# A change to a kernel

A Trainium2 kernel in Tile for eight cores. Each change is traced through the code before it is run; then its result is given, and at the end why.

## The inputs

From the reference program:

~~~python
kernel_name = 'mk_seq_postln_d1_jaxref_r8_3449e5'
~~~

The reference program's inputs, by name, type and shape, before any split over the cores:

~~~text
L0_attn_x: bfloat16 [2, 1024, 256]
L0_attn_Wq: bfloat16 [256, 256]
L0_attn_Wk: bfloat16 [256, 64]
L0_attn_Wv: bfloat16 [256, 64]
L0_attn_Wo: bfloat16 [256, 256]
L0_ffn_router_w: bfloat16 [8, 256]
L0_ffn_gate_up_proj: bfloat16 [8, 256, 1024]
L0_ffn_down_proj: bfloat16 [8, 512, 256]
L0_ffn_shared_gate_w: bfloat16 [256, 512]
L0_ffn_shared_up_w: bfloat16 [256, 512]
L0_ffn_shared_down_w: bfloat16 [512, 256]
~~~

## The kernel

This version passes the check below.

~~~python
import numpy as np
import concourse.bass as bass
import concourse.tile as tile
from concourse import mybir
BF = mybir.dt.bfloat16
F32 = mybir.dt.float32
U32 = mybir.dt.uint32
OP = mybir.AluOpType
AF = mybir.ActivationFunctionType
AX = mybir.AxisListType
ET = mybir.EngineType
SLOPES = [2.0 ** (-0.5 * (i + 1)) for i in range(4)]
NBLK = [2, 2, 3, 3]
STEPS = [(0, 0), (1, 0), (2, 0), (3, 0), (0, 1), (1, 1), (2, 1), (3, 1), (2, 2), (3, 2)]
CAP = 64
def input_shard_spec():
    return {"L0_attn_x": ("core_a", None, None)}
def _consts():
    c = np.zeros((8, 128, 16), np.float32)
    p = np.arange(128, dtype=np.float64)
    for i, (g, d) in enumerate(STEPS):
        c[:, :, i] = (SLOPES[g] * (p - 64 - 128 * d)).astype(np.float32)
    c[:, :, 10] = (np.arange(8) % 4 != 0).astype(np.float32)[:, None]
    c[:, :, 11] = 1e-5
    return c
def kernel(tc, ins, outs):
    nc = tc.nc
    x = ins["L0_attn_x"]
    out = outs[0]
    V, S, G, T = nc.vector, nc.scalar, nc.gpsimd, nc.tensor
    cdram = nc.inline_tensor(_consts(), name="kconst")
    with tc.sbuf_pool(name="sb", bufs=1) as P, tc.sbuf_pool(name="wk", bufs=3) as W, tc.psum_pool(
        name="pss", bufs=2
    ) as PS, tc.psum_pool(name="pso", bufs=2) as PO, tc.psum_pool(name="psm", bufs=2) as PM, tc.manual_schedule(
        engines={ET.PE, ET.Activation, ET.DVE, ET.Pool, ET.SP}
    ):
        wq = P.tile([128, 2, 256], BF, name="wq")
        wk = P.tile([128, 2, 64], BF, name="wk")
        wv = P.tile([128, 2, 64], BF, name="wv")
        wo = P.tile([128, 2, 256], BF, name="wo")
        rw = P.tile([8, 256], BF, name="rw")
        sgw = P.tile([128, 2, 512], BF, name="sgw")
        suw = P.tile([128, 2, 512], BF, name="suw")
        sdw = P.tile([128, 4, 256], BF, name="sdw")
        gu = P.tile([128, 8, 2, 1024], BF, name="gu")
        dn = P.tile([128, 8, 4, 256], BF, name="dn")
        xo = P.tile([128, 2, 256], BF, name="xo")
        xh = P.tile([128, 2, 256], BF, name="xh")
        cst = P.tile([128, 16], F32, name="cst")
        kn = lambda ap: ap.rearrange("(n p) d -> p n d", p=128)
        nc.scalar.dma_start(out=wq[:], in_=kn(ins["L0_attn_Wq"]))
        nc.scalar.dma_start(out=wk[:], in_=kn(ins["L0_attn_Wk"]))
        nc.scalar.dma_start(out=wv[:], in_=kn(ins["L0_attn_Wv"]))
        S.preload_act_table_set("natural_log_exp_and_others")
        pid_sp = nc.sync.partition_id()
        r_sp = nc.sync.snap(pid_sp % 4)
        nc.sync.dma_start(out=xo[:], in_=kn(x[0, bass.ds(r_sp * 256, 256), :]))
        nc.sync.dma_start(out=xh[:], in_=kn(x[0, bass.ds(((r_sp + 3) % 4) * 256, 256), :]))
        nc.sync.dma_start(out=cst[:], in_=cdram[bass.ds(pid_sp, 1)].rearrange("o p f -> (o p) f"))
        nc.sync.dma_start(out=wo[:], in_=kn(ins["L0_attn_Wo"]))
        nc.sync.dma_start(out=rw[:], in_=ins["L0_ffn_router_w"][:, :])
        nc.sync.dma_start(out=sgw[:], in_=kn(ins["L0_ffn_shared_gate_w"]))
        nc.sync.dma_start(out=suw[:], in_=kn(ins["L0_ffn_shared_up_w"]))
        nc.sync.dma_start(out=sdw[:], in_=kn(ins["L0_ffn_shared_down_w"]))
        for e in range(8):
            nc.sync.dma_start(out=gu[:, e], in_=kn(ins["L0_ffn_gate_up_proj"][e]))
            nc.sync.dma_start(out=dn[:, e], in_=kn(ins["L0_ffn_down_proj"][e]))
        ident = P.tile([128, 128], BF, name="ident")
        tri = P.tile([128, 128], BF, name="tri")
        upx = P.tile([128, 128], BF, name="upx")
        onesb = P.tile([128, 128], BF, name="onesb")
        G.memset(onesb[:], 1.0)
        G.affine_select(out=ident[:], in_=onesb[:], pattern=[[-1, 128]], compare_op=OP.is_equal, fill=0.0, base=0, channel_multiplier=1)
        G.affine_select(out=tri[:], in_=onesb[:], pattern=[[1, 128]], compare_op=OP.is_ge, fill=0.0, base=0, channel_multiplier=-1)
        G.affine_select(out=upx[:], in_=onesb[:], pattern=[[1, 128]], compare_op=OP.is_gt, fill=0.0, base=0, channel_multiplier=-1)
        io512 = P.tile([128, 512], BF, name="io512")
        G.iota(io512[:], pattern=[[1, 512]], base=-256, channel_multiplier=0, allow_small_or_imprecise_dtypes=True)
        eoff = P.tile([128, 16], BF, name="eoff")
        G.iota(eoff[:], pattern=[[0, 2], [CAP, 8]], base=-256, channel_multiplier=0, allow_small_or_imprecise_dtypes=True)
        junk = P.tile([128, 512], BF, name="junk")
        wqp = P.tile([128, 2, 2, 4, 4, 32], BF, name="wqp")
        wkp = P.tile([128, 2, 2, 4, 32], BF, name="wkp")
        wva = P.tile([128, 2, 4, 17], BF, name="wva")
        xT = P.tile([128, 2, 512], BF, name="xT")
        V.memset(junk[:].bitcast(U32), 0)
        V.memset(wqp[:].rearrange("p l k j g d -> p (l k j g d)").bitcast(U32), 0)
        V.memset(wkp[:].rearrange("p l k g d -> p (l k g d)").bitcast(U32), 0)
        V.memset(wva[:], 0.0)
        def warm(n, w=512):
            jp = PM.tile([128, 512], F32, name="jp", tag="m")
            for _ in range(n):
                T.matmul(jp[:, 0:w], onesb[:], junk[:, 0:w], start=True, stop=True)
        warm(6)
        for k in range(2):
            wqv = wq[:, k, :].rearrange("p (g j d) -> p j g d", g=4, j=4)
            V.tensor_copy(wqp[:, 0, k, :, :, 0:16], wqv)
            V.tensor_copy(wqp[:, 1, k, :, 2:4, 0:16], wqv[:, :, 0:2])
            V.tensor_copy(wqp[:, 1, k, :, 0:2, 0:16], wqv[:, :, 2:4])
        wkv = wk[:].rearrange("p k (g d) -> p k g d", g=4)
        V.tensor_copy(wkp[:, 0, :, :, 0:16], wkv)
        V.tensor_copy(wkp[:, 1, :, 2:4, 0:16], wkv[:, :, 0:2])
        V.tensor_copy(wkp[:, 1, :, 0:2, 0:16], wkv[:, :, 2:4])
        V.tensor_copy(wva[:, :, :, 0:16], wv[:].rearrange("p k (g d) -> p k g d", g=4))
        for i, xx in enumerate((xo, xh)):
            tp = PO.tile([128, 2, 256], BF, name="tp", tag="o")
            for h in range(2):
                for n in range(2):
                    T.transpose(tp[:, h, n * 128 : n * 128 + 128], xx[:, n, h * 128 : h * 128 + 128], ident[:])
            (V.tensor_copy if i == 0 else S.copy)(xT[:, :, 256 - 256 * i : 512 - 256 * i], tp[:])
        kT = [P.tile([128, 384], BF, name=f"kT{t}") for t in range(2)]
        qT = [P.tile([128, 4, 128], BF, name=f"qT{t}") for t in range(2)]
        warm(1)
        for t in range(2):
            qps = PS.tile([128, 4, 128], F32, name="qps", tag="s")
            for j in range(4):
                for k in range(2):
                    T.matmul(qps[:, j, :], wqp[:, t, k, j].rearrange("p g d -> p (g d)"), xT[:, k, 256 + 128 * t : 384 + 128 * t], start=k == 0, stop=k == 1)
            (V.tensor_copy if t == 0 else S.copy)(qT[t][:], qps[:])
        for t in range(2):
            kps = PM.tile([128, 384], F32, name="kps", tag="m")
            for k in range(2):
                T.matmul(kps[:], wkp[:, t, k].rearrange("p g d -> p (g d)"), xT[:, k, 128 * t : 384 + 128 * t], start=k == 0, stop=k == 1)
            (V.tensor_copy if t == 0 else S.copy)(kT[t][:], kps[:])
        vps = PM.tile([128, 4, 4, 17], F32, name="vps", tag="m")
        va = P.tile([128, 4, 4, 17], BF, name="va")
        def v_proj():
            for b in range(4):
                for k in range(2):
                    T.matmul(vps[:, b].rearrange("p g d -> p (g d)"), xT[:, k, 128 * b : 128 * b + 128], wva[:, k].rearrange("p g d -> p (g d)"), start=k == 0, stop=k == 1)
            V.tensor_scalar(va[:, 0:2], vps[:, 0:2], cst[:, 10:11], None, OP.mult)
            V.tensor_copy(va[:, 2:4], vps[:, 2:4])
            V.tensor_copy(va[:, 0:2, :, 16:17], cst[:, 10:11, None, None].to_broadcast([128, 2, 4, 1]))
            V.memset(va[:, 2:4, :, 16:17], 1.0)
        o = [PO.tile([128, 16, 17], F32, name=f"o{t}", tag="o") for t in range(2)]
        first = [True, True]
        pts = {}
        def s_step(i):
            gi, d = STEPS[i]
            s = PS.tile([128, 2, 512], F32, name="s", tag="s")
            for t in range(2):
                st = 32 * ((gi + 2 * t) % 4)
                T.matmul(s[:, t, :], kT[t][st : st + 16, (2 - d) * 128 : (3 - d) * 128], qT[t][st : st + 16, :, :], start=True, stop=True)
            pt = W.tile([128, 2, 4, 128], BF, name="pt")
            S.activation(pt[:].rearrange("p t j q -> p (t j q)"), s[:].rearrange("p t c -> p (t c)"), AF.Exp, bias=cst[:, i : i + 1], scale=0.25)
            pts[i] = pt
        def mask(i):
            if STEPS[i][1] == 0:
                pv = pts[i][:].rearrange("p t j q -> p (t j) q")
                V.tensor_tensor(pv, pv, tri[:, None, :].to_broadcast([128, 8, 128]), OP.mult)
        def av_step(i):
            gi, d = STEPS[i]
            for t in range(2):
                for j in range(4):
                    T.matmul(o[t][:, 4 * gi + j, :], pts[i][:, t, j, :], va[:, 2 + t - d, gi, :], start=first[t], stop=i == 9, skip_group_check=True)
                    first[t] = False
        s_step(0)
        s_step(1)
        v_proj()
        rwT = P.tile([128, 2, 8], BF, name="rwT")
        rwc = P.tile([128, 2, 8], F32, name="rwc")
        rwp = P.tile([128, 2, 2, 8], BF, name="rwp")
        rtp = PM.tile([128, 2, 8], BF, name="rtp", tag="m")
        for k in range(2):
            T.transpose(rtp[:, k, :], rw[:, k * 128 : k * 128 + 128], ident[0:8, 0:8])
        V.tensor_copy(rwT[:], rtp[:])
        swp = PM.tile([128, 8], F32, name="swp", tag="m")
        for k in range(2):
            T.matmul(swp[:], onesb[:], rwT[:, k, :], start=k == 0, stop=k == 1)
        for k in range(2):
            V.scalar_tensor_tensor(rwc[:, k, :], swp[:], -1.0 / 256.0, rwT[:, k, :], OP.mult, OP.add)
        G.tensor_copy(rwp[:, 0], rwc[:])
        G.tensor_tensor(rwp[:, 1], rwc[:], rwp[:, 0], OP.subtract)
        for i in range(2, 10):
            mask(i - 2)
            s_step(i)
            av_step(i - 2)
            if i > 4:
                warm(1)
        mask(8)
        av_step(8)
        av_step(9)
        warm(2)
        yps = [PS.tile([128, 256], F32, name=f"yps{t}", tag="s") for t in range(2)]
        rhi = P.tile([128, 2, 2, 128], BF, name="rhi")
        rlo = P.tile([128, 2, 2, 128], BF, name="rlo")
        onT = []
        recs = []
        for t in range(2):
            rec = W.tile([128, 16], F32, name="rec")
            V.reciprocal(rec[:], o[t][:, :, 16])
            recs.append(rec)
        for t in range(2):
            on = W.tile([128, 16, 16], BF, name="on")
            V.tensor_tensor(on[:], o[t][:, :, 0:16], recs[t][:, :, None].to_broadcast([128, 16, 16]), OP.mult)
            otp = PM.tile([128, 2, 128], BF, name="otp", tag="m")
            onf = on[:].rearrange("p h d -> p (h d)")
            for k in range(2):
                T.transpose(otp[:, k, :], onf[:, k * 128 : k * 128 + 128], ident[:])
            oT = W.tile([128, 2, 128], BF, name="oT")
            S.copy(oT[:], otp[:])
            onT.append(oT)
        lg = PM.tile([128, 2, 8], F32, name="lg", tag="m")
        rTs = []
        for t in range(2):
            rT = PO.tile([128, 2, 128], F32, name="rT", tag="o")
            for h in range(2):
                T.matmul(rT[:, h, :], ident[:], xT[:, h, 256 + 128 * t : 384 + 128 * t], start=True, stop=False)
                for k in range(2):
                    T.matmul(rT[:, h, :], wo[:, k, h * 128 : h * 128 + 128], onT[t][:, k, :], start=False, stop=k == 1)
            S.copy(rhi[:, t], rT[:])
            V.tensor_tensor(rlo[:, t], rT[:], rhi[:, t], OP.subtract)
        for t in range(2):
            T.matmul(yps[t][:], ident[:], xo[:, t, :], start=True, stop=False)
            for k in range(2):
                T.matmul(yps[t][:], onT[t][:, k, :], wo[:, k, :], start=False, stop=k == 1)
        st = P.tile([128, 2, V.BN_STATS_DIM], F32, name="st")
        mv = P.tile([128, 2, V.BN_AGGR_DIM], F32, name="mv")
        rs = P.tile([128, 2], F32, name="rs")
        nb = P.tile([128, 2], F32, name="nb")
        mx = P.tile([128, 2, 1], F32, name="mx")
        oh = P.tile([128, 2, 8], BF, name="oh")
        for t in range(2):
            for n, (src, wi) in enumerate(((rhi, 0), (rhi, 1), (rlo, 0))):
                for k in range(2):
                    T.matmul(lg[:, t, :], src[:, t, k, :], rwp[:, wi, k, :], start=n + k == 0, stop=n + k == 3)
        warm(1)
        V.bn_stats(st[:, 0, :], yps[0][:])
        V.tensor_reduce(mx[:], lg[:], AX.X, OP.max)
        V.tensor_tensor(oh[:], lg[:], mx[:].to_broadcast([128, 2, 8]), OP.is_ge)
        pre = PM.tile([128, 2, 8], F32, name="pre", tag="m")
        pf = pre[:].rearrange("p t e -> p (t e)")
        T.matmul(pf, onesb[0:1, :], eoff[0:1, :], start=True, stop=False)
        T.matmul(pre[:, 1, :], onesb[:], oh[:, 0, :], start=False, stop=False, skip_group_check=True)
        T.matmul(pf, upx[:], oh[:].rearrange("p t e -> p (t e)"), start=False, stop=True)
        V.bn_stats(st[:, 1, :], yps[1][:])
        for t in range(2):
            V.bn_aggr(mv[:, t, :], st[:, t, :])
        S.activation(rs[:], mv[:, :, 1], AF.Ln, bias=cst[:, 11:12])
        S.activation(rs[:], rs[:], AF.Exp, scale=-0.5)
        pos = P.tile([128, 2], F32, name="pos")
        pj = P.tile([128, 2, 8], F32, name="pj")
        pm = P.tile([128, 2, 512], BF, name="pm")
        for t in range(2):
            V.scalar_tensor_tensor(pj[:, t, :], pre[:, t, :], 1.0, oh[:, t, :], OP.mult, OP.mult, accum_out=pos[:, t : t + 1])
        V.scalar_tensor_tensor(nb[:], mv[:, :, 0], -1.0, rs[:], OP.mult, OP.mult)
        mlg = P.tile([128, 2], F32, name="mlg")
        V.tensor_tensor(mlg[:], mx[:, :, 0], rs[:], OP.mult)
        x1b = P.tile([128, 2, 256], BF, name="x1b")
        for t in range(2):
            S.activation(x1b[:, t, :], yps[t][:], AF.Identity, bias=nb[:, t : t + 1], scale=rs[:, t : t + 1])
        th = P.tile([128, 2], F32, name="th")
        S.activation(th[:], mlg[:], AF.Exp, scale=-1.0)
        S.preload_act_table_set("silu_and_others")
        V.tensor_scalar(pm[:, 0, :], io512[:], pos[:, 0:1], None, OP.is_equal)
        V.tensor_scalar(pm[:, 1, :], io512[:], pos[:, 1:2], None, OP.is_equal)
        warm(2)
        xtp = PM.tile([128, 2, 256], BF, name="xtp", tag="m")
        for t in range(2):
            for k in range(2):
                T.transpose(xtp[:, k, t * 128 : t * 128 + 128], x1b[:, t, k * 128 : k * 128 + 128], ident[:])
        x1T = P.tile([128, 2, 256], BF, name="x1T")
        V.tensor_scalar(th[:], th[:], 1.0, None, OP.add)
        V.reciprocal(th[:], th[:])
        x1s = P.tile([128, 2, 256], BF, name="x1s")
        for t in range(2):
            V.tensor_scalar(x1s[:, t, :], x1b[:, t, :], th[:, t : t + 1], None, OP.mult)
        V.tensor_copy(x1T[:], xtp[:])
        gps = PS.tile([128, 4, 256], F32, name="gps", tag="s")
        ups = PS.tile([128, 4, 256], F32, name="ups", tag="s")
        sg = P.tile([128, 4, 256], BF, name="sg")
        sa = P.tile([128, 4, 256], BF, name="sa")
        xs = P.tile([128, 2, 512], BF, name="xs")
        ops = [PO.tile([128, 256], F32, name=f"ops{t}", tag="o") for t in range(2)]
        def shared(w, ps):
            for f in range(4):
                for k in range(2):
                    T.matmul(ps[:, f, :], w[:, k, f * 128 : f * 128 + 128], x1T[:, k, :], start=k == 0, stop=k == 1)
        xps = [PM.tile([128, 512], F32, name=f"xps{k}", tag="m") for k in range(2)]
        for k in range(2):
            for t in range(2):
                T.matmul(xps[k][:], x1s[:, t, k * 128 : k * 128 + 128], pm[:, t, :], start=t == 0, stop=t == 1)
        S.copy(xs[:, 0, :], xps[0][:])
        V.tensor_copy(xs[:, 1, :], xps[1][:])
        pmT = P.tile([128, 4, 256], BF, name="pmT")
        ptp = PM.tile([128, 4, 256], BF, name="ptp", tag="m")
        shared(sgw, gps)
        S.activation(sg[:], gps[:], AF.Silu)
        shared(suw, ups)
        for c in range(4):
            for t in range(2):
                T.transpose(ptp[:, c, t * 128 : t * 128 + 128], pm[:, t, c * 128 : c * 128 + 128], ident[:])
        ys = P.tile([128, 4, 256], BF, name="ys")
        eas = {}
        def gu_step(pr):
            gp = PS.tile([128, 2, 2, 256], F32, name="gp", tag="s")
            for el in range(2):
                e = 2 * pr + el
                for c in range(8):
                    for k in range(2):
                        T.matmul(
                            gp[:, el, c // 4, (c % 4) * CAP : (c % 4 + 1) * CAP],
                            gu[:, e, k, c * 128 : c * 128 + 128],
                            xs[:, k, e * CAP : e * CAP + CAP],
                            start=k == 0,
                            stop=k == 1,
                        )
            eg = W.tile([128, 2, 256], BF, name="eg")
            ea = W.tile([128, 2, 256], BF, name="ea")
            S.activation(eg[:], gp[:, :, 0, :], AF.Silu)
            V.tensor_tensor(ea[:], gp[:, :, 1, :], eg[:], OP.mult)
            eas[pr] = ea
        def dn_step(pr):
            yp = PM.tile([128, 256], F32, name="yp", tag="m")
            for f in range(4):
                for el in range(2):
                    T.matmul(yp[el * 64 : el * 64 + 64, :], eas[pr][:, el, f * CAP : f * CAP + CAP], dn[:, 2 * pr + el, f, :], start=f == 0, stop=f == 3, skip_group_check=True)
            S.copy(ys[:, pr, :], yp[:])
        def comb(c, t):
            T.matmul(ops[t][:], pmT[:, c, t * 128 : t * 128 + 128], ys[:, c, :], start=False, stop=c == 3, skip_group_check=True)
        V.tensor_tensor(sa[:], ups[:], sg[:], OP.mult)
        gu_step(0)
        S.copy(pmT[:], ptp[:])
        gu_step(1)
        for t in range(2):
            T.matmul(ops[t][:], ident[:], x1b[:, t, :], start=True, stop=False, skip_group_check=True)
            for f in range(4):
                T.matmul(ops[t][:], sa[:, f, t * 128 : t * 128 + 128], sdw[:, f, :], start=False, stop=False, skip_group_check=True)
        dn_step(0)
        gu_step(2)
        dn_step(1)
        gu_step(3)
        S.preload_act_table_set("natural_log_exp_and_others")
        dn_step(2)
        for c in range(2):
            for t in range(2):
                comb(c, t)
        dn_step(3)
        for t in range(2):
            comb(2, t)
        for t in range(2):
            comb(3, t)
        x2 = [P.tile([128, 256], BF, name=f"x2{t}") for t in range(2)]
        ev = [P.tile([128, 8, 256], BF, name=f"ev{t}") for t in range(2)]
        ov = out[:].flatten_outer_dims().rearrange("(r n p) d -> n p r d", r=8, p=128)
        st2 = P.tile([128, 2, V.BN_STATS_DIM], F32, name="st2")
        mv2 = P.tile([128, 2, V.BN_AGGR_DIM], F32, name="mv2")
        rs2 = P.tile([128, 2], F32, name="rs2")
        for t in range(2):
            V.bn_stats(st2[:, t, :], ops[t][:])
            V.bn_aggr(mv2[:, t, :], st2[:, t, :])
            S.activation(rs2[:, t : t + 1], mv2[:, t, 1:2], AF.Ln, bias=cst[:, 11:12])
            S.activation(rs2[:, t : t + 1], rs2[:, t : t + 1], AF.Exp, scale=-0.5)
        V.tensor_scalar(x2[0][:], ops[0][:], mv2[:, 0, 0:1], rs2[:, 0:1], OP.subtract, OP.mult)
        nb2 = P.tile([128, 1], F32, name="nb2")
        G.tensor_scalar(nb2[:], mv2[:, 1, 0:1], -1.0, rs2[:, 1:2], OP.mult, OP.mult)
        S.activation(x2[1][:], ops[1][:], AF.Identity, bias=nb2[:], scale=rs2[:, 1:2])
        with tc.collective(replica_groups=[list(range(8))], shared_outs=[ev[0][:], ev[1][:]], sems=2) as cc:
            for t in range(2):
                cc.remote_dma_broadcast_einops(ev[t][:], x2[t][:], remote_sem=cc.sems[t], repeat="R p f -> S p R f")
            for t in range(2):
                cc.wait_inc(cc.sems[t], 16, acquire=[ev[t][:]])
                nc.sync.dma_start(out=ov[t], in_=ev[t][:])
~~~

## The check

Each version is built for the chip and then run in the instruction-level simulator with its race detector on. The run must end, and the outputs must be finite and agree with the reference within bounds. A version can fail by a data race, a semaphore race, a deadlock, NaN or inf, wrong values, a read of memory that it has not written, or a refusal by the build. The simulator fills memory that was never written with NaN and refuses most reads of bytes that still belong to an earlier tile. Tile gives a tile its slot at its first write; tiles of one tag take their slots in the order in which the code first writes them, while other ready work may be reordered; a deadlock over slots is found when the kernel is built. The race detector takes semaphore waits and drains, with what follows from them, as order. Queue order serves between TensorE's matmuls and transposes, except in the row-tile case below; on another engine it does not order a compute instruction's write after an earlier compute instruction's read, whatever the distance. It also counts as data races, when nothing orders them, two engines on one PSUM bank and 32-partition quadrant, reads included; two matmuls from different row tiles of one tiling mode into one bank and quadrant; and two Pool instructions in which different Q7 cores both read or both write the same 16 partitions, the cores being counted from each operand's start partition. A wait on an engine's compute instruction covers its earlier compute instructions. Most reads of SBUF or PSUM bytes last written under another tensor's name are refused, padding included.

## Change 1, to the kernel above

~~~diff
--- before.py
+++ after.py
@@ -1,3 +1,4 @@
+from contextlib import ExitStack
 import numpy as np
 import concourse.bass as bass
 import concourse.tile as tile
@@ -13,15 +14,20 @@
 NBLK = [2, 2, 3, 3]
 STEPS = [(0, 0), (1, 0), (2, 0), (3, 0), (0, 1), (1, 1), (2, 1), (3, 1), (2, 2), (3, 2)]
 CAP = 64
+QK2 = 6300.0
 def input_shard_spec():
     return {"L0_attn_x": ("core_a", None, None)}
 def _consts():
-    c = np.zeros((8, 128, 16), np.float32)
+    c = np.zeros((8, 128, 32), np.float32)
     p = np.arange(128, dtype=np.float64)
     for i, (g, d) in enumerate(STEPS):
         c[:, :, i] = (SLOPES[g] * (p - 64 - 128 * d)).astype(np.float32)
     c[:, :, 10] = (np.arange(8) % 4 != 0).astype(np.float32)[:, None]
     c[:, :, 11] = 1e-5
+    for s in range(4):
+        c[:, 32 * s : 32 * s + 32, 12 + s] = 1.0
+    c[:, :, 16] = 256.0 * (np.arange(8) % 4)[:, None] + p
+    c[:, :, 17:25] = 8.0 - np.arange(8)
     return c
 def kernel(tc, ins, outs):
     nc = tc.nc
@@ -46,7 +52,7 @@
         dn = P.tile([128, 8, 4, 256], BF, name="dn")
         xo = P.tile([128, 2, 256], BF, name="xo")
         xh = P.tile([128, 2, 256], BF, name="xh")
-        cst = P.tile([128, 16], F32, name="cst")
+        cst = P.tile([128, 32], F32, name="cst")
         kn = lambda ap: ap.rearrange("(n p) d -> p n d", p=128)
         nc.scalar.dma_start(out=wq[:], in_=kn(ins["L0_attn_Wq"]))
         nc.scalar.dma_start(out=wk[:], in_=kn(ins["L0_attn_Wk"]))
@@ -65,6 +71,10 @@
         for e in range(8):
             nc.sync.dma_start(out=gu[:, e], in_=kn(ins["L0_ffn_gate_up_proj"][e]))
             nc.sync.dma_start(out=dn[:, e], in_=kn(ins["L0_ffn_down_proj"][e]))
+        stack = ExitStack()
+        ev = [P.tile([128, 8, 256], BF, name=f"ev{t}") for t in range(2)]
+        kall = P.tile([1, 8, 1], F32, name="kall")
+        cc = stack.enter_context(tc.collective(replica_groups=[list(range(8))], shared_outs=[ev[0][:], ev[1][:], kall[:]], sems=3))
         ident = P.tile([128, 128], BF, name="ident")
         tri = P.tile([128, 128], BF, name="tri")
         upx = P.tile([128, 128], BF, name="upx")
@@ -156,6 +166,14 @@
         s_step(0)
         s_step(1)
         v_proj()
+        strips = P.tile([128, 4], BF, name="strips")
+        sqq = P.tile([128, 2, 512], BF, name="sqq")
+        sqk = P.tile([128, 2, 128], BF, name="sqk")
+        G.tensor_copy(strips[:], cst[:, 12:16])
+        for t in range(2):
+            qf = qT[t][:].rearrange("p j q -> p (j q)")
+            G.tensor_tensor(sqq[:, t, :], qf, qf, OP.mult)
+            G.tensor_tensor(sqk[:, t, :], kT[t][:, 256:384], kT[t][:, 256:384], OP.mult)
         rwT = P.tile([128, 2, 8], BF, name="rwT")
         rwc = P.tile([128, 2, 8], F32, name="rwc")
         rwp = P.tile([128, 2, 2, 8], BF, name="rwp")
@@ -174,12 +192,15 @@
             mask(i - 2)
             s_step(i)
             av_step(i - 2)
-            if i > 4:
-                warm(1)
         mask(8)
         av_step(8)
         av_step(9)
-        warm(2)
+        nps = PS.tile([128, 10, 4], F32, name="nps", tag="s")
+        for t in range(2):
+            for j in range(4):
+                T.matmul(nps[:, 4 * t + j, :], sqq[:, t, j * 128 : j * 128 + 128], strips[:], start=True, stop=True)
+            T.matmul(nps[:, 8 + t, :], sqk[:, t, :], strips[:], start=True, stop=True)
+        warm(1)
         yps = [PS.tile([128, 256], F32, name=f"yps{t}", tag="s") for t in range(2)]
         rhi = P.tile([128, 2, 2, 128], BF, name="rhi")
         rlo = P.tile([128, 2, 2, 128], BF, name="rlo")
@@ -199,6 +220,9 @@
             oT = W.tile([128, 2, 128], BF, name="oT")
             S.copy(oT[:], otp[:])
             onT.append(oT)
+        gm = P.tile([128, 2], BF, name="gm")
+        V.tensor_reduce(gm[:, 0:1], nps[:, 0:8, :], AX.XY, OP.max)
+        V.tensor_reduce(gm[:, 1:2], nps[:, 8:10, :], AX.XY, OP.max)
         lg = PM.tile([128, 2, 8], F32, name="lg", tag="m")
         rTs = []
         for t in range(2):
@@ -253,7 +277,12 @@
         S.preload_act_table_set("silu_and_others")
         V.tensor_scalar(pm[:, 0, :], io512[:], pos[:, 0:1], None, OP.is_equal)
         V.tensor_scalar(pm[:, 1, :], io512[:], pos[:, 1:2], None, OP.is_equal)
-        warm(2)
+        gtp = PO.tile([1, 512], F32, name="gtp", tag="o")
+        for i in range(2):
+            T.matmul(gtp[:, i * 128 : i * 128 + 128], gm[:, i : i + 1], ident[:], start=True, stop=True)
+        for t in range(2):
+            T.matmul(gtp[:, 256:264], onesb[:, 0:1], oh[:, t, :], start=t == 0, stop=t == 1)
+        warm(1)
         xtp = PM.tile([128, 2, 256], BF, name="xtp", tag="m")
         for t in range(2):
             for k in range(2):
@@ -265,6 +294,21 @@
         for t in range(2):
             V.tensor_scalar(x1s[:, t, :], x1b[:, t, :], th[:, t : t + 1], None, OP.mult)
         V.tensor_copy(x1T[:], xtp[:])
+        chk = P.tile([1, 4], F32, name="chk")
+        kmx = P.tile([1, 1], F32, name="kmx")
+        V.tensor_reduce(kmx[:], gtp[:, 128:256], AX.X, OP.max)
+        V.tensor_reduce(chk[:, 0:1], gtp[:, 0:128], AX.X, OP.max)
+        V.tensor_reduce(chk[:, 2:3], gtp[:, 256:264], AX.X, OP.max)
+        V.tensor_reduce(chk[:, 3:4], gtp[:, 256:264], AX.X, OP.add)
+        cc.remote_dma_broadcast_einops(kall[:], kmx[:], remote_sem=cc.sems[2], repeat="R p f -> S p R f")
+        cc.wait_inc(cc.sems[2], 16, acquire=[kall[:]])
+        km = P.tile([1, 8], F32, name="km")
+        oki = P.tile([1, 1], mybir.dt.int32, name="oki")
+        G.tensor_scalar(km[:], kall[:, :, 0], chk[:, 0:1], QK2, OP.mult, OP.is_le)
+        for n in (4, 2, 1):
+            G.tensor_tensor(km[:, 0:n], km[:, 0:n], km[:, n : 2 * n], OP.mult)
+        G.tensor_scalar(chk[:, 2:3], chk[:, 2:3], float(CAP), km[:, 0:1], OP.is_le, OP.mult)
+        G.tensor_scalar(oki[:], chk[:, 3:4], 256.0, chk[:, 2:3], OP.is_equal, OP.mult)
         gps = PS.tile([128, 4, 256], F32, name="gps", tag="s")
         ups = PS.tile([128, 4, 256], F32, name="ups", tag="s")
         sg = P.tile([128, 4, 256], BF, name="sg")
@@ -339,24 +383,164 @@
             comb(2, t)
         for t in range(2):
             comb(3, t)
+        okv = nc.values_load(oki[:], min_val=0, max_val=1)
+        def slow():
+            xf = P.tile([128, 8, 256], BF, name="xf")
+            xTf = P.tile([128, 2, 1024], BF, name="xTf")
+            vf = P.tile([128, 8, 64], BF, name="vf")
+            nc.sync.dma_start(out=xf[:], in_=kn(x[0]))
+            for n in range(8):
+                tp = PM.tile([128, 2, 128], BF, name="tpf", tag="m")
+                for k in range(2):
+                    T.transpose(tp[:, k, :], xf[:, n, k * 128 : k * 128 + 128], ident[:])
+                V.tensor_copy(xTf[:, :, n * 128 : n * 128 + 128], tp[:])
+            kTf = [P.tile([128, 1024], BF, name=f"kTf{t}") for t in range(2)]
+            for t in range(2):
+                for c in range(2):
+                    kp = PM.tile([128, 512], F32, name="kpf", tag="m")
+                    for k in range(2):
+                        T.matmul(kp[:], wkp[:, t, k].rearrange("p g d -> p (g d)"), xTf[:, k, 512 * c : 512 * c + 512], start=k == 0, stop=k == 1)
+                    V.tensor_copy(kTf[t][:, 512 * c : 512 * c + 512], kp[:])
+            for n in range(8):
+                vp = PM.tile([128, 64], F32, name="vpf", tag="m")
+                for k in range(2):
+                    T.matmul(vp[:], xTf[:, k, n * 128 : n * 128 + 128], wv[:, k, :], start=k == 0, stop=k == 1)
+                V.tensor_copy(vf[:, n, :], vp[:])
+            rel = P.tile([128, 1024], F32, name="rel")
+            cm = P.tile([128, 1024], F32, name="cm")
+            bias = P.tile([128, 1024], F32, name="bias")
+            onf = P.tile([128, 2, 256], BF, name="onf")
+            S.preload_act_table_set("natural_log_exp_and_others")
+            for t in range(2):
+                G.iota(rel[:], pattern=[[1, 1024]], base=-128 * t, channel_multiplier=0, allow_small_or_imprecise_dtypes=True)
+                V.tensor_scalar(rel[:], rel[:], cst[:, 16:17], None, OP.subtract)
+                V.tensor_scalar(cm[:], rel[:], 0.0, -1e30, OP.is_gt, OP.mult)
+                for g in range(4):
+                    V.scalar_tensor_tensor(bias[:], rel[:], SLOPES[g], cm[:], OP.mult, OP.add)
+                    sp = 32 * ((g + 2 * t) % 4)
+                    for j in range(4):
+                        s = PS.tile([128, 1024], F32, name="sf", tag="s")
+                        for c in range(2):
+                            T.matmul(s[:, 512 * c : 512 * c + 512], qT[t][sp : sp + 16, j, :], kTf[t][sp : sp + 16, 512 * c : 512 * c + 512], start=True, stop=True)
+                        z = W.tile([128, 1024], F32, name="z")
+                        m = W.tile([128, 1], F32, name="m")
+                        l = W.tile([128, 1], F32, name="l")
+                        pe = W.tile([128, 1024], BF, name="pe")
+                        pT = W.tile([128, 8, 128], BF, name="pT")
+                        V.scalar_tensor_tensor(z[:], s[:], 0.25, bias[:], OP.mult, OP.add)
+                        V.tensor_reduce(m[:], z[:], AX.X, OP.max)
+                        V.tensor_scalar(m[:], m[:], -1.0, None, OP.mult)
+                        S.activation(pe[:], z[:], AF.Exp, bias=m[:], accum_out=l[:])
+                        pp = PM.tile([128, 8, 128], BF, name="pp", tag="m")
+                        for n in range(8):
+                            T.transpose(pp[:, n, :], pe[:, n * 128 : n * 128 + 128], ident[:])
+                        S.copy(pT[:], pp[:])
+                        oo = PO.tile([128, 16], F32, name="oo", tag="o")
+                        for n in range(8):
+                            T.matmul(oo[:], pT[:, n, :], vf[:, n, 16 * g : 16 * g + 16], start=n == 0, stop=n == 7)
+                        V.reciprocal(l[:], l[:])
+                        V.tensor_scalar(onf[:, t, 64 * g + 16 * j : 64 * g + 16 * j + 16], oo[:], l[:], None, OP.mult)
+            yf = [PS.tile([128, 256], F32, name=f"yf{t}", tag="s") for t in range(2)]
+            ah = W.tile([128, 2, 128], BF, name="ah")
+            al = W.tile([128, 2, 128], BF, name="al")
+            oT = W.tile([128, 2, 128], BF, name="oTf")
+            lf = P.tile([128, 2, 8], F32, name="lf")
+            for t in range(2):
+                otp = PM.tile([128, 2, 128], BF, name="otf", tag="m")
+                for k in range(2):
+                    T.transpose(otp[:, k, :], onf[:, t, k * 128 : k * 128 + 128], ident[:])
+                V.tensor_copy(oT[:], otp[:])
+                rT = PO.tile([128, 2, 128], F32, name="rTf", tag="o")
+                for h in range(2):
+                    T.matmul(rT[:, h, :], ident[:], xT[:, h, 256 + 128 * t : 384 + 128 * t], start=True, stop=False)
+                    for k in range(2):
+                        T.matmul(rT[:, h, :], wo[:, k, h * 128 : h * 128 + 128], oT[:, k, :], start=False, stop=k == 1)
+                V.tensor_copy(ah[:], rT[:])
+                V.tensor_tensor(al[:], rT[:], ah[:], OP.subtract)
+                T.matmul(yf[t][:], ident[:], xo[:, t, :], start=True, stop=False)
+                for k in range(2):
+                    T.matmul(yf[t][:], oT[:, k, :], wo[:, k, :], start=False, stop=k == 1)
+                lp = PM.tile([128, 8], F32, name="lp", tag="m")
+                for n, (src, wi) in enumerate(((ah, 0), (ah, 1), (al, 0))):
+                    for k in range(2):
+                        T.matmul(lp[:], src[:, k, :], rwp[:, wi, k, :], start=n + k == 0, stop=n + k == 3)
+                V.tensor_copy(lf[:, t, :], lp[:])
+            m8 = P.tile([128, 2, 1], F32, name="m8")
+            w8 = P.tile([128, 2, 8], F32, name="w8")
+            x1f = P.tile([128, 2, 256], BF, name="x1f")
+            x1fT = P.tile([128, 2, 256], BF, name="x1fT")
+            V.tensor_reduce(mx[:], lf[:], AX.X, OP.max)
+            V.tensor_tensor(w8[:], lf[:], mx[:].to_broadcast([128, 2, 8]), OP.is_ge)
+            V.tensor_tensor(w8[:], w8[:], cst[:, None, 17:25].to_broadcast([128, 2, 8]), OP.mult)
+            V.tensor_reduce(m8[:], w8[:], AX.X, OP.max)
+            V.tensor_tensor(w8[:], w8[:], m8[:].to_broadcast([128, 2, 8]), OP.is_equal)
+            for t in range(2):
+                V.bn_stats(st[:, t, :], yf[t][:])
+                V.bn_aggr(mv[:, t, :], st[:, t, :])
+            S.activation(rs[:], mv[:, :, 1], AF.Ln, bias=cst[:, 11:12])
+            S.activation(rs[:], rs[:], AF.Exp, scale=-0.5)
+            V.tensor_tensor(mlg[:], mx[:, :, 0], rs[:], OP.mult)
+            S.activation(th[:], mlg[:], AF.Exp, scale=-1.0)
+            V.tensor_scalar(th[:], th[:], 1.0, None, OP.add)
+            V.reciprocal(th[:], th[:])
+            xp = PM.tile([128, 2, 256], BF, name="xpf", tag="m")
+            for t in range(2):
+                V.tensor_scalar(x1f[:, t, :], yf[t][:], mv[:, t, 0:1], rs[:, t : t + 1], OP.subtract, OP.mult)
+                V.tensor_scalar(w8[:, t, :], w8[:, t, :], th[:, t : t + 1], None, OP.mult)
+                for k in range(2):
+                    T.transpose(xp[:, k, t * 128 : t * 128 + 128], x1f[:, t, k * 128 : k * 128 + 128], ident[:])
+            V.tensor_copy(x1fT[:], xp[:])
+            S.preload_act_table_set("silu_and_others")
+            ow = [PO.tile([128, 256], F32, name=f"ow{t}", tag="o") for t in range(2)]
+            for t in range(2):
+                T.matmul(ow[t][:], ident[:], x1f[:, t, :], start=True, stop=False, skip_group_check=True)
+            for e in range(-1, 8):
+                if e < 0:
+                    xe = x1fT
+                else:
+                    xn = W.tile([128, 2, 256], BF, name="xn")
+                    xe = W.tile([128, 2, 256], BF, name="xe")
+                    xq = PM.tile([128, 2, 256], BF, name="xq", tag="m")
+                    for t in range(2):
+                        V.tensor_scalar(xn[:, t, :], x1f[:, t, :], w8[:, t, e : e + 1], None, OP.mult)
+                        for k in range(2):
+                            T.transpose(xq[:, k, t * 128 : t * 128 + 128], xn[:, t, k * 128 : k * 128 + 128], ident[:])
+                    V.tensor_copy(xe[:], xq[:])
+                for f in range(4):
+                    hp = PS.tile([128, 2, 256], F32, name="hp", tag="s")
+                    for u in range(2):
+                        for k in range(2):
+                            w = (sgw, suw)[u][:, k, f * 128 : f * 128 + 128] if e < 0 else gu[:, e, k, 512 * u + 128 * f : 512 * u + 128 * f + 128]
+                            T.matmul(hp[:, u, :], w, xe[:, k, :], start=k == 0, stop=k == 1)
+                    hg = W.tile([128, 256], BF, name="hg")
+                    ha = W.tile([128, 256], BF, name="ha")
+                    S.activation(hg[:], hp[:, 0, :], AF.Silu)
+                    V.tensor_tensor(ha[:], hp[:, 1, :], hg[:], OP.mult)
+                    for t in range(2):
+                        T.matmul(ow[t][:], ha[:, t * 128 : t * 128 + 128], sdw[:, f, :] if e < 0 else dn[:, e, f, :], start=False, stop=e == 7 and f == 3, skip_group_check=True)
+            S.preload_act_table_set("natural_log_exp_and_others")
+            return ow
         x2 = [P.tile([128, 256], BF, name=f"x2{t}") for t in range(2)]
-        ev = [P.tile([128, 8, 256], BF, name=f"ev{t}") for t in range(2)]
         ov = out[:].flatten_outer_dims().rearrange("(r n p) d -> n p r d", r=8, p=128)
         st2 = P.tile([128, 2, V.BN_STATS_DIM], F32, name="st2")
         mv2 = P.tile([128, 2, V.BN_AGGR_DIM], F32, name="mv2")
         rs2 = P.tile([128, 2], F32, name="rs2")
-        for t in range(2):
-            V.bn_stats(st2[:, t, :], ops[t][:])
-            V.bn_aggr(mv2[:, t, :], st2[:, t, :])
-            S.activation(rs2[:, t : t + 1], mv2[:, t, 1:2], AF.Ln, bias=cst[:, 11:12])
-            S.activation(rs2[:, t : t + 1], rs2[:, t : t + 1], AF.Exp, scale=-0.5)
-        V.tensor_scalar(x2[0][:], ops[0][:], mv2[:, 0, 0:1], rs2[:, 0:1], OP.subtract, OP.mult)
         nb2 = P.tile([128, 1], F32, name="nb2")
-        G.tensor_scalar(nb2[:], mv2[:, 1, 0:1], -1.0, rs2[:, 1:2], OP.mult, OP.mult)
-        S.activation(x2[1][:], ops[1][:], AF.Identity, bias=nb2[:], scale=rs2[:, 1:2])
-        with tc.collective(replica_groups=[list(range(8))], shared_outs=[ev[0][:], ev[1][:]], sems=2) as cc:
-            for t in range(2):
-                cc.remote_dma_broadcast_einops(ev[t][:], x2[t][:], remote_sem=cc.sems[t], repeat="R p f -> S p R f")
-            for t in range(2):
-                cc.wait_inc(cc.sems[t], 16, acquire=[ev[t][:]])
-                nc.sync.dma_start(out=ov[t], in_=ev[t][:])
+        def ln2(ops):
+            for t in range(2):
+                V.bn_stats(st2[:, t, :], ops[t][:])
+                V.bn_aggr(mv2[:, t, :], st2[:, t, :])
+                S.activation(rs2[:, t : t + 1], mv2[:, t, 1:2], AF.Ln, bias=cst[:, 11:12])
+                S.activation(rs2[:, t : t + 1], rs2[:, t : t + 1], AF.Exp, scale=-0.5)
+            V.scalar_tensor_tensor(nb2[:], mv2[:, 1, 0:1], -1.0, rs2[:, 1:2], OP.mult, OP.mult)
+            S.activation(x2[1][:], ops[1][:], AF.Identity, bias=nb2[:], scale=rs2[:, 1:2])
+            V.tensor_scalar(x2[0][:], ops[0][:], mv2[:, 0, 0:1], rs2[:, 0:1], OP.subtract, OP.mult)
+        ln2(ops)
+        with tc.If(okv == 0):
+            ln2(slow())
+        for t in range(2):
+            cc.remote_dma_broadcast_einops(ev[t][:], x2[t][:], remote_sem=cc.sems[t], repeat="R p f -> S p R f")
+        for t in range(2):
+            cc.wait_inc(cc.sems[t], 16, acquire=[ev[t][:]])
+            nc.sync.dma_start(out=ov[t], in_=ev[t][:])
+        stack.close()
~~~

### Trace

1. Hunks in order.
 - Imports and constants: `QK2`, `ExitStack`; `_consts` widens from 16 to 32 columns (12–15 strip masks, 16 query position, 17–24 the values 8..1); `cst` becomes [128, 32].
 - Collective: `ev` moves up, `kall` [1, 8, 1] is new, `cc` opens early with three semaphores.
 - Norms: `strips`, `sqq`, `sqk` on Pool; the loop's `warm` calls go; `nps` takes tag "s"; `gm` is reduced to bf16.
 - Check: `gtp` takes tag "o"; `kmx`, `chk`, one remote broadcast on `cc.sems[2]`, `km`, `oki`.
 - Tail: `values_load`, `slow()`, `ln2` called once always and once under `tc.If(okv == 0)`, then the two broadcasts.

2. Does the wider constant still match its load? `cdram[bass.ds(pid_sp, 1)]` rearranges to [128, 32], and `cst` is [128, 32]. The expression `256.0 * (np.arange(8) % 4)[:, None] + p` has shape (8, 128). Columns 25–31 are zeros, so nothing read is unwritten.

3. Slots of tag "s", two of two banks each. The tail order is s8, s9, `nps`, `yps0`, `yps1`. `nps` waits for the Exp of s8, and `yps0` for that of s9. `yps1` waits for the two `gm` reductions. Can that wait close a cycle? The Vector queue holds rec, on0, on1, then `gm`, which needs only `nps`; TensorE issues `nps` before the `otp` transposes and both before `yps1`. The Pool inputs `sqq` and `sqk` need `qT`, `kT`, and Pool's next work, `rwp`, feeds nothing before the logits. No cycle.

4. `nps` arithmetic. Each of ten matmuls has start and stop set and its own four columns, 0–3 up to 36–39. PSUM's first flag clears bits and not data, per the Trainium skill's PSUM page, so earlier finished columns survive. With the lhsT [128, 128] and rhs `strips` [128, 4], the output is [128, 4]; rows 16–31 of every strip are zero from the padded weights. The reads cover 0:8 and 8:10, all written.

5. Is a bf16 output of `tensor_reduce` refused as low-precision accumulation? The operation is `OP.max`, which selects and sums nothing. The rounding may shift a norm by about 0.4%, and it only steers a branch. The printed lines do not show the builder's test, so a small doubt stays.

6. Tag "o", two slots of one bank, after the two `tp` tiles: o0, o1, rT0, rT1, `gtp`, ops0, ops1. `gtp` follows rT0, whose readers are `S.copy(rhi...)` and the `rlo` subtract, both issued earlier. ops1 takes the slot of `gtp` and waits for four Vector reductions, placed after the `x1T` copy. Those need `gm`, `oh` and `gtp`, and neither they nor the Vector work before them need anything behind the first write of ops1, so ops1 cannot hang. In `gtp`, columns 0:128 and 128:256 are single matmuls; columns 256:264 open with start at t=0 and add at t=1, with no start between. The reads stop at 264.

7. The tag "m" order loses whole `jp` tiles only. `lg`, `jp`, `pre`, `jp`, `xtp` alternate as in the passing text, since `warm(1)` and `warm(2)` each take one tile.

8. Flag computation on Pool. `km` = (kall·q ≤ 6300), eight values. The loop multiplies 0:4 by 4:8, 0:2 by 2:4, 0:1 by 1:2. `chk[:, 2:3]` becomes (count ≤ 64)·km, and `oki` becomes (sum == 256)·that, 0 or 1, inside `values_load`'s bounds. All operands are SBUF on partition 0, so Q7 core 0 alone works and no cross-core overlap arises. `chk` column 1 is never written and never read.

9. Does the broadcast wait count agree? `cc.wait_inc(cc.sems[2], 16, ...)` uses 16 with the same helper and eight-core group as `ev`; the passing code shows eight senders meeting 16. The payload is [1, 1] into [1, 8, 1], matching `p R f` with p=1. How the helper divides a one-partition transfer is not printed. Every core sends before it waits, and semaphore 2 is separate from 0 and 1, so no other increment can satisfy this wait.

10. Could a fast peer write `kall` or `ev` too early? `ev` and `kall` are declared before the collective opens, and no local instruction writes either, so no earlier local access conflicts. `ev` is read only after its own acquire.

11. `ln2(ops)` comes before the branch. Vector reads ops0 and ops1, then Activation reads `ops[1]` after `nb2`, which depends on the Vector statistics. `x2[0]` reads bank ops0 while Activation is on ops1; different banks. `nb2` on Vector replaces the Pool form with equal algebra.

12. `slow()` when taken. `oo` needs the ops slots, whose last readers stand before the If. `sf` is [128, 1024] fp32, exactly two banks, and its two matmuls share one row tile and go to different banks. From g=0 to g=1 the row tile changes 0 to 32, yet the slot waits for the Vector read in between. `pp` is 2 KiB, one bank. For yf0, yf1 both "s" slots are live, and the first `hp` comes after the last `yf` read by `x1f`. ow0, ow1 hold both "o" slots, and nothing later asks for one.

13. Values in `slow()`. For r=1, t=1, p=5, `rel` is k − 128 − 261 = k − 389, the right query position. The causal term is −1e30 where rel > 0. Strip `32 * ((g + 2 * t) % 4)` fits the swapped `wkp`, and the output column 64g+16j is head 4g+j. The expert weight 8−e picks the first tie. Residual and `w8`-scaled inputs repeat the fast path's form, and `silu` and `natural_log` sets are switched around the loop. Either branch leaves a correct `x2`.

14. Control flow. `oki` has no later writer. No remote send or wait sits inside the If, so cores that branch differently still meet at the final broadcasts; the slower one is only late.

15. Space. The new large tiles are xf, xTf and kTf at 4 KiB each, 12 KiB of rel/cm/bias and roughly 40 KiB in `W`. Together with about 115 KiB earlier, the total is near 180 KiB of some 208 KiB; the margin is over 20 KiB.

16. Weighing. No printed line leads to a race, a cycle or an unwritten read. What remains are builder matters: the bf16 `max` output, a one-partition broadcast, and an If inside an open collective under manual scheduling. The riskiest new access is the Pool read of `kall`, closed by `cc.wait_inc(cc.sems[2], 16, acquire=[kall[:]])`. The forecast is a pass, with refusal or a hang at that broadcast as the leading alternatives.

Verdict before the run: it passes the check (chance of passing: 68 in 100).

### Result

The version passed the check.

## Why change 1 passed

A near version deadlocked:

~~~text
concourse.bass_interp.DeadlockException: Deadlock detected!
Tile oo_963 (needed by I-964, InstMatmult from kernel.py::440) is waiting for a slot of tag 'o' of pool 'pso' (bufs=2); all of that tag's slots are held by ops0_567, ops1_568.
If the tiles on a line above must be live at the same time, raise bufs= for their tag or give some of them another tag.
Core 0, ins I-965, InstMatmult from kernel.py::440 deadlocked waiting for instruction I-964, InstMatmult from kernel.py::440 to start in instruction I-965
Core 0, ins I-966, InstMatmult from kernel.py::440 deadlocked waiting for instruction I-965, InstMatmult from kernel.py::440 to start in instruction I-966
[cut]
~~~

From that version to this one:

~~~diff
--- before.py
+++ after.py
@@ -492,6 +492,7 @@
             V.tensor_copy(x1fT[:], xp[:])
             S.preload_act_table_set("silu_and_others")
-            for t in range(2):
-                T.matmul(ops[t][:], ident[:], x1f[:, t, :], start=True, stop=False, skip_group_check=True)
+            ow = [PO.tile([128, 256], F32, name=f"ow{t}", tag="o") for t in range(2)]
+            for t in range(2):
+                T.matmul(ow[t][:], ident[:], x1f[:, t, :], start=True, stop=False, skip_group_check=True)
             for e in range(-1, 8):
                 if e < 0:
@@ -517,6 +518,7 @@
                     V.tensor_tensor(ha[:], hp[:, 1, :], hg[:], OP.mult)
                     for t in range(2):
-                        T.matmul(ops[t][:], ha[:, t * 128 : t * 128 + 128], sdw[:, f, :] if e < 0 else dn[:, e, f, :], start=False, stop=e == 7 and f == 3, skip_group_check=True)
+                        T.matmul(ow[t][:], ha[:, t * 128 : t * 128 + 128], sdw[:, f, :] if e < 0 else dn[:, e, f, :], start=False, stop=e == 7 and f == 3, skip_group_check=True)
             S.preload_act_table_set("natural_log_exp_and_others")
+            return ow
         x2 = [P.tile([128, 256], BF, name=f"x2{t}") for t in range(2)]
         ov = out[:].flatten_outer_dims().rearrange("(r n p) d -> n p r d", r=8, p=128)
@@ -525,5 +527,5 @@
         rs2 = P.tile([128, 2], F32, name="rs2")
         nb2 = P.tile([128, 1], F32, name="nb2")
-        def ln2():
+        def ln2(ops):
             for t in range(2):
                 V.bn_stats(st2[:, t, :], ops[t][:])
@@ -534,8 +536,7 @@
             S.activation(x2[1][:], ops[1][:], AF.Identity, bias=nb2[:], scale=rs2[:, 1:2])
             V.tensor_scalar(x2[0][:], ops[0][:], mv2[:, 0, 0:1], rs2[:, 0:1], OP.subtract, OP.mult)
-        ln2()
+        ln2(ops)
         with tc.If(okv == 0):
-            slow()
-            ln2()
+            ln2(slow())
         for t in range(2):
             cc.remote_dma_broadcast_einops(ev[t][:], x2[t][:], remote_sem=cc.sems[t], repeat="R p f -> S p R f")
~~~

The place where the near version broke is PSUM tag `o`: pool `pso` has `bufs=2`, and the fallback needs those slots for `oo`, `rTf` and its accumulators. In the passing version, `ops` is last used by `ln2(ops)` before `with tc.If(okv == 0):`. Both slots are then free for `oo`. At the end of the arm, `ow = [PO.tile([128, 256], F32, name=f"ow{t}", tag="o") for t in range(2)]` takes the tag's two slots again, after `oo` and `rTf` are done with them; no later tile asks for that tag, and `return ow` hands them to `ln2(slow())`.

The near version wrote `T.matmul(ops[t][:], ident[:], x1f[:, t, :], ...)` inside `slow()` and read `ops` again in the second `ln2()`. `ops0` and `ops1` therefore stayed live across `oo`. The message says so: `oo_963`, needed by I-964, waits while the slots "are held by ops0_567, ops1_568". I-965 and I-966 queue behind it.

The rule comes from the message and Tile's slot scheme: a tile holds its slot until its last use, and one written before an If and used inside it holds it until that If ends. The deadlock was found at build, so nothing reached a chip. Whether the pass executed the slow arm is not shown, so the pass does not show that its values are right.

The trace in hindsight. The forecast was right. Step 12 decided it: "`oo` needs the ops slots, whose last readers stand before the If", with `ow0`, `ow1` last on the tag. Recounted: `pp` is 8·128·2 = 2048 bytes; r=1, t=1, p=5 gives position 389; the space total comes to about 183 KiB.

Step 5 left the builder's test on the bf16 `max` unseen, and step 9 the one-partition division in the broadcast helper; the pass settles both for this check, as it does the If inside an open collective. The broadcast into `kall`, with `repeat=`, is a push in which each sender adds 2 to every receiver's semaphore, so eight give the 16 announced; `cc.wait_inc` itself holds no engine, and the Pool read of `kall` is what waits. Step 13's arithmetic in the arm stays not run, as far as shown.

To carry over. When a conditional arm adds tiles to a full PSUM tag, check that the tiles holding its slots have their last use before the arm; reusing an outer accumulator late in the arm keeps its slot through every earlier tile of that tag.
